# A change to a kernel

A Trainium2 kernel in raw Bass. Each change is traced through the code before it is run; then its result is given, and at the end why.

## The inputs

From the reference program:

~~~python
kernel_name = 'mk_hybrid_d1_jaxref_r8_3c020f'
~~~

The reference program's inputs, by name, type and shape:

~~~text
L0_attn_a_hidden_states: float32 [4, 512, 128]
L0_attn_a_rms1_w: float32 [128]
L0_attn_a_rms2_w: float32 [128]
L0_attn_a_in_proj_w: float32 [128, 512]
L0_attn_a_conv_w: float32 [256, 1, 4]
L0_attn_a_conv_b: float32 [256]
L0_attn_a_x_proj_w: float32 [256, 96]
L0_attn_a_dt_proj_w: float32 [64, 256]
L0_attn_a_dt_proj_b: float32 [256]
L0_attn_a_A_log: float32 [256, 16]
L0_attn_a_D_skip: float32 [256]
L0_attn_a_out_proj_w: float32 [256, 128]
L0_attn_a_router_w: float32 [128, 8]
L0_attn_a_Wg: float32 [8, 128, 512]
L0_attn_a_Wu: float32 [8, 128, 512]
L0_attn_a_Wd: float32 [8, 512, 128]
L0_attn_b_W_dq: float32 [64, 128]
L0_attn_b_W_uq: float32 [128, 64]
L0_attn_b_W_dkv: float32 [64, 128]
L0_attn_b_W_uk: float32 [128, 64]
L0_attn_b_W_uv: float32 [128, 64]
L0_attn_b_W_o: float32 [128, 128]
L0_ffn_w_gate: int32 [384, 128]
L0_ffn_w_up: int32 [384, 128]
L0_ffn_w_down: int32 [128, 384]
~~~

## The kernel

This version passes the check below. Parts that the changes do not touch are left out, as marked.

~~~python
from contextlib import ExitStack
import concourse.bass as bass
from concourse import mybir
F32 = mybir.dt.float32
BF16 = mybir.dt.bfloat16
F32R = mybir.dt.float32r
I32 = mybir.dt.int32
U32 = mybir.dt.uint32
ALU = mybir.AluOpType
ACT = mybir.ActivationFunctionType
AX = mybir.AxisListType.X
P = 128
EPS = 1e-5
NEG = -1.0e38
class Chain:
    def __init__(self, eng, sem):
        self.eng, self.sem, self.n = eng, sem, 0
    def link(self, ins):
        self.n += 1
        ins.then_inc(self.sem, 1)
        self.eng.wait_ge(self.sem, self.n)
def build(nc, x_in, rms1_w, rms2_w, in_proj_w, conv_w, conv_b, x_proj_w, dt_proj_w, dt_proj_b,
          A_log, D_skip, out_proj_w, router_w, Wg, Wu, Wd, W_dq, W_uq, W_dkv, W_uk, W_uv, W_o,
          w_gate, w_up, w_down, out):
    NB, L, D = x_in.shape
    NT = NB * L // P
    TB = L // P
    DI = in_proj_w.shape[1] // 2
    CT = DI // P
    NS = A_log.shape[1]
    DC = conv_w.shape[2]
    RK = dt_proj_w.shape[0]
    NE, _, FF = Wg.shape
    FT = FF // P
    HID = w_gate.shape[0]
    HT = HID // P
    QL, KVL = W_dq.shape[0], W_dkv.shape[0]
    NH, HS = 16, D // 16
    HG = 4
    HB = 2
    HL = HB * L
    QS = float(HS) ** -0.5
    DQ = 1.0 / 127.0
# ... lines 44 to 47 left out
    with ctx:
        def sb(name, shape, dt=F32):
            return ctx.enter_context(nc.sbuf_tensor(name, shape, dt))
        def sem(name):
            return ctx.enter_context(nc.semaphore(name))
        ps = ctx.enter_context(nc.psum_tensor("ps", [P, 8, 512], F32))
        def bank(k, n=1):
            return ps[:, k, :] if n == 1 else ps[:, k:k + n, :]
# ... lines 56 to 62 left out
        ident = sb("ident", [P, P])
# ... lines 64 to 80 left out
        ARENA = 32 * 1024
        arena = sb("arena", [P, ARENA])
        at = [0]
        LATE = 4 * CT * HL
        with nc.sbuf_tensor("late", [P, LATE], F32) as late:
# ... lines 86 to 89 left out
        x_lo = sb("x_lo", [P, NB, L], F32R)
        def late_carve(first, shape):
            n = 1
            for d in shape:
                n *= d
            names = " ".join(f"a{i}" for i in range(len(shape)))
            return late[:, first:first + n].rearrange(f"p ({names}) -> p {names}",
                                                      **{f"a{i}": d for i, d in enumerate(shape)})
        def carve(shape, dt=F32):
            n = 1
            for s in shape:
                n *= s
            words = n if dt != BF16 else n // 2
            a = arena[:, at[0]:at[0] + words]
            at[0] += words
            assert at[0] <= ARENA, at[0]
            if dt != F32:
                a = a.bitcast(dt)
            names = " ".join(f"a{i}" for i in range(len(shape)))
            if len(shape) == 1:
                return a
            return a.rearrange(f"p ({names}) -> p {names}", **{f"a{i}": s for i, s in enumerate(shape)})
# ... lines 112 to 130 left out
        dx = carve([CT, HL])
        dts = carve([HB, L])
        bc3 = carve([HL], BF16)
        scan_from = at[0]
        v = carve([HB, CT, L])
        u = carve([HB, CT, L])
        bcr = carve([HB, L])
        bcp = carve([HB, 2, L], BF16)
        v_to = at[0]
        at[0] = scan_from
        RING = 4
        dBx = late_carve(0, [RING, HL])
        hst = carve([2, HL])
        hC = carve([RING, HL])
        at[0] = max(at[0], v_to)
        wint = carve([3, HID], I32)
        wflt = carve([3, HID])
        adq, auq, adkv, auk, auv, ao = (carve([P]) for _ in range(6))
        auqT, aoT, aqqT, akT, av = (carve([P]) for _ in range(5))
        bs = carve([2, HL])
        at[0] = scan_from
        rmax = carve([NT, 8])
        ridx = carve([NT, 8], U32)
        req = carve([2, NT, NE])
        at[0] = moe_from
        sg = carve([2, L])
        hh = carve([2, FT, L])
        moe_to = at[0]
        at[0] = 0
        QR = 7 * HS
        MR = QR + 3
        SL = 3
# ... lines 163 to 217 left out
        s_pad = sem("attn_padding_ready")
        s_rs = sem("reciprocal_sum_ready")
        s_u = sem("softplus_log_ready")
        s_dl = sem("delta_ready")
        s_dx = sem("dx_ready")
        s_bps = sem("b_broadcast_done")
        s_cps = sem("c_broadcast_done")
        s_bs = sem("b_copied")
        s_da = sem("dA_ready")
        s_dbx = sem("dBx_ready")
        s_scan = sem("scan_done")
        s_hc = sem("hC_ready")
        s_ys = sem("y_summed")
        s_yg = sem("y_gated")
        s_op = sem("out_proj_done")
        s_r = sem("residual_ready")
        s_h2 = sem("h2_ready")
        s_tr2 = sem("h2_transposed")
        s_h2T = sem("h2T_ready")
        s_rt = sem("router_done")
        s_rx = sem("router_logits_copied")
        s_rs2 = sem("router_shifted")
        s_re = sem("router_exp")
        s_wt = sem("router_weights_ready")
        s_mw = [sem(f"expert_loaded{k}") for k in range(2)]
# ... lines 243 to 284 left out
        block = ctx.enter_context(nc.Block())
        def wait(eng, s, n):
            if not isinstance(n, int) or n > 0:
                eng.wait_ge(s, n)
        def tiles(b):
            return slice(TB * b, TB * b + TB)
        max_rows = bank(7).bitcast(BF16)[0:6 * (NH // 4), 0:L]
        def ffn_input(p, b):
            return (xT[:, 0, :], xT[:, 1, :], xE[:, 0:L], xT[:, 0, :])[b] if p else h2T[:, b, :]
        def o_bank(b, qt):
            return 6 if b == NB - 1 and qt % 2 else 7
        def tiles_of(h):
            return slice(2 * TB * h, 2 * TB * h + 2 * TB)
        def state_of(h, e, n):
            return (h * CT + e) * NS + n
        def mamba_in(h, c):
            return h2T[:, HB + c, :] if h else xT[:, c, :]
        loads = [(w1c[:, :], rms1_w.rearrange("(p o) -> p o", o=1)),
                 (w2c[:, :], rms2_w.rearrange("(p o) -> p o", o=1)),
                 (ipw[:, :], in_proj_w), (dtw[0:RK, :], dt_proj_w), (rw[:, :], router_w),
                 (convw[:, :, :], conv_w.rearrange("(e p) o k -> p e (o k)", p=P)),
                 (aneg[:, :, :], A_log.rearrange("(e p) n -> p e n", p=P)),
                 (opw[:, :, :], out_proj_w.rearrange("(e p) d -> p e d", p=P))]
        loads += [(dst[:, e:e + 1], src[e * P:e * P + P].rearrange("(p o) -> p o", o=1))
                  for e in range(CT) for dst, src in ((convb, conv_b), (dtb, dt_proj_b), (dsk, D_skip))]
        loads.append((xpw[:, :, :], x_proj_w.rearrange("(e p) n -> p e n", p=P)))
        def turn(rows, cols=P):
            turn.n += 1
            return ps[0:rows, (turn.n - 1) % 4, 0:cols]
        turn.n = 0
        prep = []
        for src, dst in ((0, wgT), (1, wuT), (2, None)):
# ... lines 317 to 329 left out
        NPREP = len(prep)
        turns = (((0, 0, 0), (0, 2, P)), ((1, 0, 0), (1, 2, P)), ((0, 1, 0), (1, 1, 2 * P)), ((0, 3, 0),), ((1, 3, 0),))
        TURNS = len(turns)
        PAIRS, UNITS, LAG = NH // 2, (NH // 4) * TB, 2
        HP = PAIRS // 2
        uses = {"qk": "qk_rest", "o_turn": "o_add"}
        PATTERN = (("maxima", 0, "use", "maxima", 1, "maxima", "values", "short"),
# ... lines 337 to 377 left out
        last = NB - 1
# ... lines 379 to 381 left out
        before = [[("f_turn", 0, 2), ("f_norm", 0, 3)], [("o_turn", last, 0), ("o_turn", last, 1)] + later]
# ... lines 383 to 391 left out
        def attend(parts, events):
            for name, *args in events:
                if name in parts:
                    parts[name](*args)
        @block.sync
        def _(sp):
# ... lines 398 to 400 left out
            for b in range(NB):
                sp.dma_start(x[:, tiles(b), :], xd[b]).then_inc(s_x[b], 16)
            sp.wait_ge(s_w, 16 * len(loads))
            for dst, src in (
                (wint[:, 0, :].rearrange("p (t d) -> p t d", t=HT), w_gate.rearrange("(t p) d -> p t d", p=P)),
# ... lines 406 to 409 left out
            ):
                sp.dma_start(dst, src).then_inc(s_aw, 16)
            with sp.Fori(0, NE // 2) as pair:
                e0 = pair * 2
# ... lines 414 to 427 left out
            def place_zeros(b):
                for r in range(2):
                    sp.dma_start(qq[64 * r + QR:64 * r + 64, b % SL, :, :],
                                 zeror[0:64 - QR, :].unsqueeze(1).to_broadcast([64 - QR, PAIRS, L])
                                 ).then_inc(s_qz[b], 16)
            def place(b, w, parts):
                g = b % SL
                for n, part in enumerate(((0, 0, 1, 0, 2, 1, 1), (0, 1, 0, 2, 0, 1, 2))[w]):
                    if part in parts:
                        for r in range(2):
                            rows = slice(64 * r + HS * n, 64 * r + HS * n + HS)
                            sp.dma_start(kz[rows, g, r, :, :] if w else qq[rows, g, :, :],
                                         qp[64 * r:64 * r + 64, w, part, :]).then_inc(s_qk[b][w], 16)
            def place_first(b, w):
                if b >= SL:
                    sp.wait_ge(s_s2, 2 * UNITS * (b - SL + 1))
                if w == 0 and b:
                    place_zeros(b)
                sp.wait_ge(s_qh, 2 * b + w + 1)
                place(b, w, (0,))
            def place_rest(b, w):
                sp.wait_ge(s_qp, 2 * (2 * b + w) + 2)
                place(b, w, (1, 2))
# ... lines 451 to 457 left out
        def _(pool):
            G = nc.gpsimd
# ... lines 460 to 478 left out
            def powers(col, width):
                asked[0] += 1
                pool.wait_ge(s_var, asked[0])
                G.tensor_tensor(small[:, 2, col:col + width], small[:, 1, col:col + width],
                                neghalf[:, col:col + width], ALU.pow).then_inc(s_rstd, 1)
            for h in range(HB):
                powers(2 * TB * h, 2 * TB)
                powers(2 * TB * h, 2 * TB)
            pool.wait_ge(s_aw, 16 * 9)
            G.tensor_copy(wflt[:, :, :], wint[:, :, :]).then_inc(s_wflt, 1)
            for h in range(HB):
                pool.wait_ge(s_dl, HB * h + 1)
                G.tensor_tensor(dx[:, :, 0:L], delta[:, :, 0:L], xc[:, :, 0:L], ALU.mult).then_inc(s_dx, 1)
                pool.wait_ge(s_dx, HB * h + HB)
                for e in range(CT):
                    for n in range(NS):
                        g = state_of(h, e, n)
                        pool.wait_ge(s_bs, g + 1)
                        wait(pool, s_scan, HB * (g - RING + 1))
                        G.tensor_tensor(dBx[:, g % RING, :], dx[:, e, :], bs[:, g % 2, :],
                                        ALU.mult).then_inc(s_dbx, 1)
                powers(2 * TB * h, 2 * TB)
            pool.wait_ge(s_op, NB)
            pool.wait_ge(s_wpc, NPREP)
            pool.wait_ge(s_wt, 1)
            ch.link(G.memset(vv[:, :, :, :, :].rearrange("p b t h w -> p (b t h) w"), 0.0))
            G.memset(vv[:, :, :, :, :].rearrange("p b t h w -> p (b t h) w")[:, :, HS:HS + 1],
                     1.0).then_inc(s_pad, 1)
            G.memset(onesr[:, :], 1.0)
            G.memset(zeror[:, :], 0.0).then_inc(s_pad, 1)
            G.memset(kz[:, :, :, :, :].rearrange("p g r j l -> p (g r j l)").bitcast(F32), 0.0).then_inc(s_pad, 1)
            def norm(b):
                powers(TB * b, TB)
            def add_output(b, qt):
                pool.wait_ge(s_yn, b * TB + qt + 1)
                G.tensor_tensor(x[:, TB * b + qt, :], x[:, TB * b + qt, :], yn[:, qt, :], ALU.add).then_inc(s_ya, 1)
            def split_qk(b, w):
                n = 2 * b + w
                pool.wait_ge(s_qr, n + 1)
                if b:
                    pool.wait_ge(s_qk[b - 1][w], 16 * 14)
                G.tensor_copy(qp[:, w, 1, :], qr[:, w, :]).then_inc(s_qp, 1)
                pool.wait_ge(s_qp, 2 * n + 1)
                G.tensor_tensor(qp[:, w, 2, :], qr[:, w, :], qp[:, w, 1, :], ALU.subtract).then_inc(s_qp, 1)
            def split_max(b, q):
                k, n = b % 2, 2 * b + q
                pool.wait_ge(s_mx, (2 * b + q + 1) * HP * TURNS)
                wait(pool, s_mt, n - 3)
                js = slice(HP * q, HP * q + HP)
                src, rest = nm[:, k, :, :, js], nr[:, k, :, :, js]
                first, second, third = (m3[:, k, q, :, :, c, :] for c in range(3))
                ch.link(G.tensor_copy(first, src))
                ch.link(G.tensor_tensor(rest, src, first, ALU.subtract))
                ch.link(G.tensor_copy(second, rest))
                G.tensor_tensor(third, rest, second, ALU.subtract).then_inc(s_m3, 1)
# ... lines 534 to 536 left out
        def _(act):
            S = nc.scalar
            ch = Chain(act, s_ach)
            for dst, src in loads:
                act.dma_start(dst, src).then_inc(s_w, 16)
            S.preload_act_table(ACT.Exp)
            act.wait_ge(s_w, 16 * len(loads))
            S.activation(aneg[:, :, :], aneg[:, :, :], ACT.Exp).then_inc(s_aexp, 1)
            def mamba_input(h, c, k):
                act.wait_ge(s_tr, HB * h + c + 1)
                S.activation(mamba_in(h, c), bank(k), ACT.Copy, scale=w1c[:, 0:1]).then_inc(s_xT, 1)
            for c in range(HB):
                mamba_input(0, c, c)
            def moe_input(h):
                for c in range(HB):
                    b = HB * h + c
                    act.wait_ge(s_tr2, b + 1)
                    S.activation(h2T[:, b, :], bank(4 + c), ACT.Copy, scale=w2c[:, 0:1]).then_inc(s_h2T, 1)
            def logits(h):
                act.wait_ge(s_rt, h + 1)
                S.copy(wtok[:, tiles_of(h), :],
                       ps[:, 7 * h, 0:2 * TB * NE].rearrange("p (t e) -> p t e", e=NE)).then_inc(s_rx, 1)
            for h in range(HB):
                if h:
                    act.wait_ge(s_op, HB * h)
                for c in range(HB):
                    b = HB * h + c
                    banks = ((2, 3, 4, 5), (6, 7, 0, 1))[c]
                    for e in range(CT):
                        act.wait_ge(s_ip, 4 * b + e + 1)
                        S.copy(xip[:, c, e, 4:4 + L], bank(banks[e])).then_inc(s_xi, 1)
                    for e in range(CT):
                        act.wait_ge(s_ip, 4 * b + 2 + e + 1)
# ... lines 570 to 584 left out
                for c in range(HB):
                    b = HB * h + c
                    act.wait_ge(s_pj, b + 1)
                    S.copy(dts[0:RK, c, :], ps[0:RK, (4, 0)[c], :]).then_inc(s_dts, 1)
                S.preload_act_table_set("natural_log_exp_and_others")
                for c in range(HB):
                    b = HB * h + c
                    act.wait_ge(s_v, b + 1)
                    ch.link(S.activation(u[:, c, :, :], u[:, c, :, :], ACT.Exp))
                    S.activation(u[:, c, :, :], u[:, c, :, :], ACT.Ln, bias=1.0).then_inc(s_u, 1)
                def copy_b(g):
                    act.wait_ge(s_bps, g + 1)
                    wait(act, s_dbx, g - 1)
                    S.copy(bs[:, g % 2, :].rearrange("p (c l) -> p c l", c=HB), bank(4, 2)).then_inc(s_bs, 1)
                def decay(g, e, n, c):
                    wait(act, s_scan, HB * (g - 1) + c + 1)
                    act.wait_ge(s_dl, HB * h + c + 1)
                    S.activation(bank(6 + c), delta[:, e, c * L:c * L + L], ACT.Exp,
                                 scale=aneg[:, e, n:n + 1]).then_inc(s_da, 1)
                first = state_of(h, 0, 0)
                copy_b(first)
                copy_b(first + 1)
                for e in range(CT):
                    for n in range(NS):
                        g = state_of(h, e, n)
                        decay(g, e, n, 0)
                        if g + 2 < first + CT * NS:
                            copy_b(g + 2)
                        decay(g, e, n, 1)
            for n, (src, _, _, _, dst, _) in enumerate(prep):
                act.wait_ge(s_wp, n + 1)
                if n in (NPREP - 2, NPREP - 6):
                    S.activation(dst.rearrange("p (r d j) -> p j r d", r=2, d=HS),
                                 src.rearrange("p (j r d) -> p j r d", r=2, d=HS), ACT.Copy,
                                 scale=QS if n == NPREP - 2 else 1.0).then_inc(s_wpc, 1)
                else:
                    S.copy(dst, src).then_inc(s_wpc, 1)
            moe_input(HB - 1)
            logits(HB - 1)
            act.wait_ge(s_rs2, 1)
            S.activation(wtok[:, :, :], wtok[:, :, :], ACT.Exp).then_inc(s_re, 1)
            S.preload_act_table(ACT.Silu)
            def turn(b):
                act.wait_ge(s_at, b + 1)
                wait(act, s_av, b)
                S.copy(xA[:, 0:L], bank(7)).then_inc(s_axT, 1)
            def first_part(b, w):
                act.wait_ge(s_aq, 2 * b + w + 1)
                if b:
                    act.wait_ge(s_qk[b - 1][w], 16 * 14)
                S.copy(qp[:, w, 0, :], bank(7)).then_inc(s_qh, 1)
            def vals(b):
                act.wait_ge(s_av, b + 1)
                act.wait_ge(s_pad, 3)
                S.copy(vv[:, b, :, :, 0:HS], bank(7).rearrange("p (t h d) -> p t h d", t=TB, d=HS)).then_inc(s_vv, 1)
            def place_max(b, q):
                n = 2 * b + q
                act.wait_ge(s_mt, n + 1)
                if b:
                    act.wait_ge(s_mp[b - 1][q], 32)
                S.copy(mrow[0:6 * HP, q, :], max_rows).then_inc(s_mr, 1)
                act.wait_ge(s_mr, n + 1)
                for r in range(2):
                    act.dma_start(qq[64 * r + QR:64 * r + MR, b % SL, HP * q:HP * q + HP, :],
                                  mrow[3 * HP * r:3 * HP * (r + 1), q, :]).then_inc(s_mp[b][q], 16)
            def exps(c, q):
                kt = c % TB
                if q == 0:
                    wait(act, s_pv, c - 1)
                act.wait_ge(s_s2, 2 * c + q + 1)
                S.activation(pt[:, c % 2, 2 * q:2 * q + 2, kt * P:L], ps[:, 2 * q:2 * q + 2, kt * P:L],
                             ACT.Exp).then_inc(s_ex, 1)
            def outputs(c):
                if c % TB == TB - 1:
                    b, n = c // UNITS, c // TB
                    act.wait_ge(s_pv, c + 1)
                    wait(act, s_ott, b * TB)
                    S.copy(ot[:, n % 4, :], bank(6)).then_inc(s_ot, 1)
            def f_turn(p, b):
                act.wait_ge(s_ft, p * NB + b + 1)
                S.copy(ffn_input(p, b), bank(6 + p)).then_inc(s_fxT, 1)
            parts = dict(f_turn=f_turn, turn=turn, qk=first_part, vals=vals, place_max=place_max, scores=exps, values=outputs)
            def experts(e0, more):
                for j in range(2 * NB):
                    for f in range(FT):
                        m = e0 * (NB * FT) + (j * FT + f)
                        act.wait_ge(s_g, m + 1)
                        act.wait_ge(s_hm, m + 1)
                        S.activation(sg[:, f % 2, :], bank(f % 2), ACT.Silu).then_inc(s_sg, 1)
                        if not more and (j, f) in in_moe:
                            attend(parts, in_moe[j, f])
# ... lines 676 to 678 left out
            def ffn(p):
                attend(parts, before[p])
                for b in range(NB):
                    for f in range(HT):
                        m = (p * NB + b) * HT + f
                        act.wait_ge(s_fg, m + 1)
                        wait(act, s_fh, m - 1)
                        S.activation(fsg[:, m % 2, :], bank(m % 2), ACT.Silu, scale=DQ).then_inc(s_fs, 1)
                        attend(parts, in_ffn[p].get((b, f), []))
# ... lines 688 to 693 left out
        def _(dve):
            V = nc.vector
            ch = Chain(dve, s_dch)
            count = {"var": 0}
            def moments(src, b, n=TB):
                t0 = TB * b
                for j in range(n):
                    last = V.bn_stats(stats[:, t0 + j, :], src[:, t0 + j, :])
                ch.link(last)
                for j in range(n):
                    last = V.bn_aggr(mv[:, t0 + j, :], stats[:, t0 + j, :])
                ch.link(last)
            def power(n):
                count["var"] += 1
                n.then_inc(s_var, 1)
                dve.wait_ge(s_rstd, count["var"])
            def normalise(dst, src, t, rcol):
                return V.tensor_scalar(dst, src, mv[:, t, 0:1], rcol, ALU.subtract, ALU.mult)
            for c in range(HB):
# ... lines 713 to 738 left out
            dve.wait_ge(s_const, 2)
            dve.wait_ge(s_w, 16 * len(loads))
            dve.wait_ge(s_aexp, 1)
            V.tensor_scalar(aneg[:, :, :], aneg[:, :, :], -1.0, None, ALU.mult)
# ... lines 743 to 750 left out
            def split_input(b):
                dve.wait_ge(s_h2T, b + 1)
                ch.link(V.tensor_copy(x_hi[:, b, :], h2T[:, b, :]))
                V.tensor_tensor(x_lo[:, b, :], h2T[:, b, :], x_hi[:, b, :].bitcast(F32),
                                ALU.subtract).then_inc(s_hs, 1)
            def split_expert(e, k):
                dve.wait_ge(s_mw[k], (e - k) * 24 + 48)
                w, hi, lo = (a[:, k, 0:2, :].rearrange("p w f -> p (w f)") for a in (moew, w_hi, w_lo))
                V.tensor_copy(hi, w).then_inc(s_wh, 1)
                dve.wait_ge(s_wh, e + 1)
                V.tensor_tensor(lo, w, hi.bitcast(F32), ALU.subtract).then_inc(s_ws, 1)
            input_norm(1)
            for h in range(HB):
                for c in range(HB):
                    b = HB * h + c
                    dve.wait_ge(s_xi, 2 * b + 2)
                    acc = v[:, c, 1, :]
                    V.tensor_scalar(acc, xip[:, c, 1, 1:1 + L], convw[:, 1, 0:1], None, ALU.mult).then_inc(s_cc, 1)
                    for k in range(1, DC):
                        dve.wait_ge(s_cc, (DC - 1) * b + k)
                        V.scalar_tensor_tensor(acc, xip[:, c, 1, 1 + k:1 + k + L], convw[:, 1, k:k + 1], acc,
                                               ALU.mult, ALU.add).then_inc(s_cd if k == DC - 1 else s_cc, 1)
                for c in range(HB):
                    b = HB * h + c
# ... lines 775 to 785 left out
                for c in range(HB):
# ... lines 787 to 791 left out
                    V.scalar_tensor_tensor(u[:, c, :, :], v[:, c, :, :], -1.0, v[:, c, :, :],
                                           ALU.mult, ALU.min).then_inc(s_v, 1)
                for c in range(HB):
                    b = HB * h + c
                    dve.wait_ge(s_u, b + 1)
                    V.scalar_tensor_tensor(delta[:, :, c * L:c * L + L], v[:, c, :, :], 0.0, u[:, c, :, :],
                                           ALU.max, ALU.add).then_inc(s_dl, 1)
                dve.wait_ge(s_dl, HB * h + HB)
                V.tensor_tensor(dx[:, :, L:HL], delta[:, :, L:HL], xc[:, :, L:HL], ALU.mult).then_inc(s_dx, 1)
                def scan(g, c):
                    cs = slice(c * L, c * L + L)
                    dve.wait_ge(s_da, HB * g + c + 1)
                    if c == 0:
                        dve.wait_ge(s_dbx, g + 1)
                    wait(dve, s_hc, g - 1)
                    V.tensor_tensor_scan(hst[:, g % 2, cs], bank(6 + c), dBx[:, g % RING, cs], 0.0,
                                         ALU.mult, ALU.add).then_inc(s_scan, 1)
                def weigh(g):
                    dve.wait_ge(s_cps, g + 1)
                    dve.wait_ge(s_scan, HB * g + HB)
                    wait(dve, s_ys, g - RING + 1)
                    V.tensor_tensor(hC[:, g % RING, :].rearrange("p (c l) -> p c l", c=HB),
                                    hst[:, g % 2, :].rearrange("p (c l) -> p c l", c=HB),
                                    bank(2, 2), ALU.mult).then_inc(s_hc, 1)
                def gate(e):
                    dve.wait_ge(s_ys, state_of(h, e, NS))
                    V.tensor_tensor(zs[:, e, :].rearrange("p (c l) -> p c l", c=HB), bank(0, 2),
                                    zs[:, e, :].rearrange("p (c l) -> p c l", c=HB), ALU.mult).then_inc(s_yg, 1)
                for e in range(CT):
                    for n in range(NS):
                        g = state_of(h, e, n)
                        scan(g, 0)
                        if e or n:
                            weigh(g - 1)
                        if e and n == 1:
                            gate(e - 1)
                        scan(g, 1)
                weigh(state_of(h, CT, -1))
                if h == HB - 1:
                    split_expert(0, 0)
                gate(CT - 1)
                for c in range(HB):
                    b = HB * h + c
                    dve.wait_ge(s_op, b + 1)
                    V.tensor_tensor(r[:, tiles(b), :], bank(4 + c).rearrange("p (j d) -> p j d", j=TB),
# ... lines 837 to 870 left out
            ch.link(V.tensor_tensor(req[:, 0], req[:, 0], req[:, 1], ALU.add))
            V.tensor_tensor(wtok[:, :, :], wtok[:, :, :], req[:, 0], ALU.mult).then_inc(s_wt, 1)
            split_input(3)
            dve.wait_ge(s_wt, 1)
            def experts(e0, more):
                def hidden(j, f):
                    m = e0 * (NB * FT) + (j * FT + f)
                    dve.wait_ge(s_sg, m + 1)
                    dve.wait_ge(s_u2, m + 1)
                    if f == 0:
                        dve.wait_ge(s_dn, e0 * NB + j + 7)
                    V.tensor_tensor(hh[:, j % 2, f, :], sg[:, f % 2, :], bank(2 + f % 2), ALU.mult).then_inc(s_hm, 1)
                def add(j):
                    b = j % NB
                    dve.wait_ge(s_dn, e0 * NB + j + 9)
                    for t in range(TB):
                        last = V.scalar_tensor_tensor(r[:, TB * b + t, :], ps[:, 4 + j % 2, t * P:t * P + P],
                                                      wtok[:, TB * b + t, bass.ds(e0 + j // NB, 1)],
                                                      r[:, TB * b + t, :], ALU.mult, ALU.add)
                    last.then_inc(s_acc, 1)
# ... lines 891 to 904 left out
            def layernorm_start(b):
                sl = slice(TB * b, TB * b + TB)
                moments(x, b)
                count["var"] += 1
                V.tensor_scalar(small[:, 1, sl], mv[:, sl, 1], EPS, None, ALU.add).then_inc(s_var, 1)
            def layernorm_end(b, k, done):
                dve.wait_ge(s_rstd, count["var"])
                for j in range(TB):
                    t = TB * b + j
                    last = normalise(nb[:, k, j, :], x[:, t, :], t, small[:, 2, t:t + 1])
                last.then_inc(done, 1)
            turned = [(s_tr2, NB)]
            def norm(b):
                dve.wait_ge(s_fa, b + 1)
                layernorm_start(b)
            def f_norm(p, b):
                if p == 0:
                    dve.wait_ge(s_acc, 2 + (NE - 1) * NB + b + 1)
                    ch.link(V.tensor_tensor(x[:, tiles(b), :], x[:, tiles(b), :], r[:, tiles(b), :], ALU.add))
                else:
                    dve.wait_ge(s_ya, TB * (b + 1))
                layernorm_start(b)
            def normalise_block(b):
                dve.wait_ge(*turned[0])
                layernorm_end(b, b % 2, s_an)
                turned[0] = (s_at, b + 1)
            def f_normalise(p, b):
                dve.wait_ge(*turned[0])
                layernorm_end(b, b % 2, s_fn)
                turned[0] = (s_ft, p * NB + b + 1)
            def rest_part(b, w):
                dve.wait_ge(s_qh, 2 * b + w + 1)
                wait(dve, s_qp, 2 * (2 * b + w - 2) + 2)
                V.tensor_tensor(qr[:, w, :], bank(7), qp[:, w, 0, :], ALU.subtract).then_inc(s_qr, 1)
            def maxima(b, j, n):
                m = (b * PAIRS + j) * TURNS + n
                dve.wait_ge(s_s1, m + 1)
                if b >= 2 and j == n == 0:
                    dve.wait_ge(s_m3, 2 * b - 2)
                wait(dve, s_mx, m - 1)
                for r, qt, col in turns[n]:
                    w = (qt + 1) * P
# ... lines 947 to 951 left out
            def finish(b, qt):
                n = b * TB + qt + 1
                dve.wait_ge(s_ott, n)
                o = bank(o_bank(b, qt)).rearrange("p (h w) -> p h w", w=32)
                V.reciprocal(rs[:, qt, :], o[:, :, HS]).then_inc(s_rs, 1)
                dve.wait_ge(s_rs, n)
                wait(dve, s_ya, n - TB)
                V.tensor_tensor(yn[:, qt, :].rearrange("p (h d) -> p h d", d=HS), o[:, :, 0:HS],
                                rs[:, qt, :].unsqueeze(2).to_broadcast([P, NH, HS]), ALU.mult).then_inc(s_yn, 1)
# ... lines 961 to 964 left out
            def ffn(p):
                def hid(b, f):
                    m = (p * NB + b) * HT + f
                    dve.wait_ge(s_fs, m + 1)
                    dve.wait_ge(s_fu, m + 1)
                    if f == 0:
                        wait(dve, s_fd, p * NB + b - 1)
                    V.tensor_tensor(fhh[:, b % 2, f, :], fsg[:, m % 2, :], bank(2 + m % 2), ALU.mult).then_inc(s_fh, 1)
                def add(b):
                    q = p * NB + b
                    dve.wait_ge(s_fd, q + 1)
                    V.scalar_tensor_tensor(x[:, tiles(b), :], bank(4 + b % 2).rearrange("p (j d) -> p j d", j=TB),
                                           DQ * DQ, x[:, tiles(b), :], ALU.mult, ALU.add).then_inc(s_fa, 1)
                attend(parts, before[p])
                for b in range(NB):
# ... lines 980 to 990 left out
        def _(pe):
            T = nc.tensor
            def mm(o, l, rr, start=True, stop=True):
                return T.matmul(o, l, rr, start=start, stop=stop)
            pe.wait_ge(s_const, 2)
            def turn_input(h, c, k):
                pe.wait_ge(s_nb, HB * h + c + 1)
                for j in range(TB):
                    last = T.transpose(ps[:, k, j * P:j * P + P], nb[:, c, j, :], ident[:])
                last.then_inc(s_tr, 1)
            for c in range(HB):
                turn_input(0, c, c)
            def prepare():
                pe.wait_ge(s_wflt, 1)
                pe.wait_ge(s_aw, 16 * 9)
                for n, (o, l, rr, turned, _, need) in enumerate(prep):
                    wait(pe, s_wpc, max(need, n - 3))
                    (T.transpose(o, l, rr) if turned else mm(o, l, rr)).then_inc(s_wp, 1)
                pe.wait_ge(s_wpc, NPREP)
            def turn_h2(h):
                for c in range(HB):
                    b = HB * h + c
                    pe.wait_ge(s_h2, b + 1)
                    for j in range(TB):
                        last = T.transpose(ps[:, 4 + c, j * P:j * P + P], nb[:, c, j, :], ident[:])
                    last.then_inc(s_tr2, 1)
            def router(h):
                pe.wait_ge(s_h2T, HB * h + HB)
                for c in range(HB):
                    for j in range(TB):
                        t = c * TB + j
                        last = mm(ps[:, 7 * h, t * NE:t * NE + NE], h2T[:, HB * h + c, j * P:j * P + P], rw[:])
                last.then_inc(s_rt, 1)
            pe.wait_ge(s_w, 16 * len(loads))
            pe.wait_ge(s_dconst, 1)
            for h in range(HB):
# ... lines 1027 to 1029 left out
                for c in range(HB):
                    banks = ((2, 3, 4, 5), (6, 7, 0, 1))[c]
                    for m in range(4):
                        mm(bank(banks[m]), ipw[:, m * P:m * P + P], mamba_in(h, c)).then_inc(s_ip, 1)
                for c in range(HB):
                    b = HB * h + c
# ... lines 1036 to 1062 left out
                for c in range(HB):
                    b = HB * h + c
                    pe.wait_ge(s_dts, b + 1)
                    for e in range(CT):
                        mm(bank((2, 6)[c] + e), dtw[0:RK, e * P:e * P + P], dts[0:RK, c, :]).then_inc(s_dtp, 1)
                pe.wait_ge(s_v, HB * h + HB)
                pe.wait_ge(s_bc3, HB * h + HB)
                def row(n):
                    return sel[0:96, n, :]
                def spread_b(g):
                    n = g % NS
                    wait(pe, s_bs, g)
                    for c in range(HB):
                        last = mm(bank(4 + c), row(n), bc3[0:96, c * L:c * L + L])
                    last.then_inc(s_bps, 1)
                def spread_c(g):
                    n = g % NS
                    for c in range(HB):
                        last = mm(bank(2 + c), row(n + NS), bc3[0:96, c * L:c * L + L])
                    last.then_inc(s_cps, 1)
                def skip(e):
                    for c in range(HB):
                        mm(bank(c), dskd[:, e, :], xc[:, e, c * L:c * L + L], stop=False)
                def ysum(g):
                    for c in range(HB):
                        last = mm(bank(c), ident[:], hC[:, g % RING, c * L:c * L + L], start=False,
                                  stop=(g % NS == NS - 1))
                    last.then_inc(s_ys, 1)
                first, end = state_of(h, 0, 0), state_of(h, CT, 0)
                spread_b(first)
                spread_c(first)
                skip(0)
                spread_b(first + 1)
                spread_b(first + 2)
                for g in range(first, end):
                    if g > first:
                        pe.wait_ge(s_hc, g)
                        spread_c(g)
                    if g + 3 < end:
                        spread_b(g + 3)
                    if g > first:
                        if (g - 1) % NS == 0 and g - 1 > first:
                            pe.wait_ge(s_yg, 2 * h + 1)
                            skip(1)
                        ysum(g - 1)
                pe.wait_ge(s_hc, end)
                ysum(end - 1)
                pe.wait_ge(s_yg, 2 * h + 2)
                for c in range(HB):
                    for j in range(TB):
                        for e in range(CT):
                            last = mm(ps[:, 4 + c, j * P:j * P + P], zs[:, e, c * L + j * P:c * L + j * P + P],
                                      opw[:, e, :], start=(e == 0), stop=(e == CT - 1))
                    last.then_inc(s_op, 1)
            prepare()
            pe.wait_ge(s_r, NB)
            turn_h2(HB - 1)
            router(HB - 1)
            def experts(e0, more):
                def gate_up(j, f):
                    k, b = j // NB, j % NB
                    m = e0 * (NB * FT) + (j * FT + f)
                    fs = slice(f * P, f * P + P)
                    if k == f == 0:
                        pe.wait_ge(s_hs, b + 1)
                    pe.wait_ge(s_hm, m + 1)
                    for i, done in enumerate((s_g, s_u2)):
                        o = bank(2 * i + f % 2)
                        mm(o, w_hi[:, k, i, fs], x_hi[:, b, :], True, False)
                        mm(o, w_hi[:, k, i, fs], x_lo[:, b, :], False, False)
                        mm(o, w_lo[:, k, i, fs], x_hi[:, b, :], False, True).then_inc(done, 1)
                def down(j):
                    k = j // NB
                    pe.wait_ge(s_hm, e0 * (NB * FT) + (j * FT + FT + 2))
                    pe.wait_ge(s_acc, e0 * NB + j + 1)
                    for t in range(TB):
                        for f in range(FT):
                            last = mm(ps[:, 4 + j % 2, t * P:t * P + P], hh[:, j % 2, f, t * P:t * P + P],
                                      moew[:, k, 2, f * P:f * P + P], start=(f == 0), stop=(f == FT - 1))
                    last.then_inc(s_dn, 1)
# ... lines 1143 to 1153 left out
            def bank7(reader, count):
                for s, n in bank7_read[0]:
                    pe.wait_ge(s, n)
                bank7_read[0] = list(zip(reader, count))
            def turn(b):
                pe.wait_ge(s_an, b + 1)
                bank7((s_axT,), (b + 1,))
                for j in range(TB):
                    last = T.transpose(ps[:, 7, j * P:j * P + P], nb[:, b % 2, j, :], ident[:])
                last.then_inc(s_at, 1)
            def qk(b, w):
                bank7((s_qh, s_qr), (2 * b + w + 1,) * 2)
                pe.wait_ge(s_axT, b + 1)
                mm(bank(7), (wqq, mT)[w][:], xA[:, 0:L]).then_inc(s_aq, 1)
            def vals(b):
                bank7((s_vv,), (b + 1,))
                for j in range(TB):
                    last = mm(ps[:, 7, j * P:j * P + P], xA[:, j * P:j * P + P], vx[:])
                last.then_inc(s_av, 1)
            def maxima(b, j, n):
                if j == n == 0:
                    for w in range(2):
                        pe.wait_ge(s_qk[b][w], 16 * 14)
                    pe.wait_ge(s_qz[b], 32)
                m = (b * PAIRS + j) * TURNS + n
                wait(pe, s_mx, m - 1)
                for r, qt, col in turns[n]:
                    w = (qt + 1) * P
                    last = mm(ps[:, 4 + m % 2, col:col + w], qq[:, b % SL, j, qt * P:qt * P + P],
                              kz[:, b % SL, r, j, 0:w])
                last.then_inc(s_s1, 1)
            def place_max(b, q):
                n = 2 * b + q
                pe.wait_ge(s_m3, n + 1)
                bank7((s_mr,), (n + 1,))
                for qt in range(TB):
                    last = T.transpose(max_rows[:, qt * P:qt * P + P],
                                       m3[:, b % 2, q, qt, :, :, :].rearrange("p r c j -> p (r c j)"), identb[:])
                last.then_inc(s_mt, 1)
            def scores(c, q):
                b, u, kt = c // UNITS, c // TB % 4, c % TB
                if c % (UNITS // 2) == 0 and q == 0:
                    pe.wait_ge(s_mp[b][u // 2], 32)
                wait(pe, s_ex, 2 * (c - 1) + q + 1)
                for r in range(2):
                    mm(ps[:, 2 * q + r, kt * P:L], kz[:, b % SL, r, 2 * u + q, kt * P:kt * P + P],
                       qq[:, b % SL, 2 * u + q, kt * P:L], stop=False)
                for r in range(2):
                    last = mm(ps[:, 2 * q + r, kt * P:kt * P + P], identb[:], kmask[:], start=False)
                last.then_inc(s_s2, 1)
            def values(c):
                b, u, kt = c // UNITS, c // TB % 4, c % TB
                pe.wait_ge(s_ex, 2 * c + 2)
                if kt == 0:
                    wait(pe, s_ot, c // TB)
                for g in range(4):
                    last = mm(ps[32 * g:32 * g + 32, 6, kt * P:L], vv[:, b, kt, 4 * u + g, :],
                              pt[:, c % 2, g, kt * P:L], start=(kt == 0), stop=(kt == TB - 1))
                last.then_inc(s_pv, 1)
            def finish(b, qt):
                pe.wait_ge(s_ot, 4 * (b + 1))
                if o_bank(b, qt) == 7:
                    bank7((s_yn,), (b * TB + qt + 1,))
                elif qt > 1:
                    pe.wait_ge(s_yn, b * TB + qt - 1)
                for u in range(4):
                    last = T.transpose(ps[:, o_bank(b, qt), u * P:u * P + P], ot[:, u, qt * P:qt * P + P], ident[:])
                last.then_inc(s_ott, 1)
            def f_turn(p, b):
                pe.wait_ge(s_fn, p * NB + b + 1)
                if p:
                    bank7((s_fxT,), (p * NB + b + 1,))
                else:
                    wait(pe, s_fxT, b)
                for j in range(TB):
                    last = T.transpose(ps[:, 6 + p, j * P:j * P + P], nb[:, b % 2, j, :], ident[:])
                last.then_inc(s_ft, 1)
# ... lines 1231 to 1237 left out
                def gate_up(b, f):
                    m = (p * NB + b) * HT + f
                    wait(pe, s_fh, m - 1)
                    mm(bank(m % 2), wgT[:, f * P:f * P + P], ffn_input(p, b)).then_inc(s_fg, 1)
                    mm(bank(2 + m % 2), wuT[:, f * P:f * P + P], ffn_input(p, b)).then_inc(s_fu, 1)
                def down(b):
                    q = p * NB + b
                    pe.wait_ge(s_fh, q * HT + HT)
                    if q == 0:
                        pe.wait_ge(s_acc, 2 + NE * NB)
                    wait(pe, s_fa, q - 1)
                    for t in range(TB):
                        for f in range(HT):
                            last = mm(ps[:, 4 + b % 2, t * P:t * P + P], fhh[:, b % 2, f, t * P:t * P + P],
                                      wdT[:, f, :], start=(f == 0), stop=(f == HT - 1))
                    last.then_inc(s_fd, 1)
# ... lines 1254 to 1268 left out
_INS = ["hidden_states", "rms1_w", "rms2_w", "in_proj_w", "conv_w", "conv_b", "x_proj_w", "dt_proj_w",
        "dt_proj_b", "A_log", "D_skip", "out_proj_w", "router_w", "Wg", "Wu", "Wd"]
_INS = ["L0_attn_a_" + n for n in _INS] + ["L0_attn_b_" + n for n in
                                           ("W_dq", "W_uq", "W_dkv", "W_uk", "W_uv", "W_o")]
_INS += ["L0_ffn_" + n for n in ("w_gate", "w_up", "w_down")]
_SHAPE = (4, 512, 128)
def kernel(**inputs):
# ... lines 1276 to 1281 left out
    for name in _INS:
        a = _np.ascontiguousarray(inputs[name])
        arrays[f"in_{name}"] = a
        args.append(nc.dram_tensor(f"in_{name}", a.shape, _mybir.dt.from_np(a.dtype), kind="ExternalInput").ap())
    out = nc.dram_tensor("out_0", _SHAPE, _mybir.dt.float32, kind="ExternalOutput").ap()
# ... lines 1287 to 1290 left out
~~~

## The check

Each version is built for the chip and then run in the instruction-level simulator with its race detector on. The run must end, and the outputs must be finite and agree with the reference within bounds. A version can fail by a data race, a semaphore race, a deadlock, NaN or inf, wrong values, a read of memory that it has not written, or a refusal by the build. The simulator fills memory that was never written with NaN and refuses most reads of bytes that still belong to an earlier tile.

## Change 1, to the kernel above

~~~diff
--- before.py
+++ after.py
@@ -140,8 +140,11 @@
         at[0] = scan_from
         RING = 4
         dBx = late_carve(0, [RING, HL])
-        hst = carve([2, HL])
+        HST = 4
+        hst = carve([HST, HL])
         hC = carve([RING, HL])
+        cp = late_carve(RING * HL, [HL])
+        hCp = late_carve(RING * HL + HL, [2, HL])
         at[0] = max(at[0], v_to)
         wint = carve([3, HID], I32)
         wflt = carve([3, HID])
@@ -227,6 +230,8 @@
         s_dbx = sem("dBx_ready")
         s_scan = sem("scan_done")
         s_hc = sem("hC_ready")
+        s_cp = sem("c_copied")
+        s_hp = sem("hC_on_pool_ready")
         s_ys = sem("y_summed")
         s_yg = sem("y_gated")
         s_op = sem("out_proj_done")
@@ -297,6 +302,19 @@
             return slice(2 * TB * h, 2 * TB * h + 2 * TB)
         def state_of(h, e, n):
             return (h * CT + e) * NS + n
+        ON_POOL, POOL_LAG, SUM_LAG = (1, 4, 7, 10), 3, 5
+        on_pool = [g for g in range(HB * CT * NS) if g % NS in ON_POOL]
+        on_dve = [g for g in range(HB * CT * NS) if g % NS not in ON_POOL]
+        sums = []
+        for g in range(HB * CT * NS):
+            if g - SUM_LAG in on_pool:
+                sums.append(g - SUM_LAG)
+            if g in on_dve:
+                sums.append(g)
+        def pool_count(g):
+            return len([p for p in on_pool if p <= g])
+        def dve_count(g):
+            return len([d for d in on_dve if d <= g])
         def mamba_in(h, c):
             return h2T[:, HB + c, :] if h else xT[:, c, :]
         loads = [(w1c[:, :], rms1_w.rearrange("(p o) -> p o", o=1)),
@@ -497,6 +515,14 @@
                         wait(pool, s_scan, HB * (g - RING + 1))
                         G.tensor_tensor(dBx[:, g % RING, :], dx[:, e, :], bs[:, g % 2, :],
                                         ALU.mult).then_inc(s_dbx, 1)
+                        p = g - POOL_LAG
+                        if p in on_pool:
+                            m = pool_count(p)
+                            pool.wait_ge(s_cp, m)
+                            pool.wait_ge(s_scan, HB * p + HB)
+                            if m > 2:
+                                pool.wait_ge(s_ys, sums.index(on_pool[m - 3]) + 1)
+                            G.tensor_tensor(hCp[:, m % 2, :], hst[:, p % HST, :], cp[:, :], ALU.mult).then_inc(s_hp, 1)
                 powers(2 * TB * h, 2 * TB)
             pool.wait_ge(s_op, NB)
             pool.wait_ge(s_wpc, NPREP)
@@ -601,6 +627,10 @@
                     act.wait_ge(s_dl, HB * h + c + 1)
                     S.activation(bank(6 + c), delta[:, e, c * L:c * L + L], ACT.Exp,
                                  scale=aneg[:, e, n:n + 1]).then_inc(s_da, 1)
+                def copy_c(g):
+                    act.wait_ge(s_cps, g + 1)
+                    wait(act, s_hp, pool_count(g) - 1)
+                    S.copy(cp[:, :].rearrange("p (c l) -> p c l", c=HB), bank(2, 2)).then_inc(s_cp, 1)
                 first = state_of(h, 0, 0)
                 copy_b(first)
                 copy_b(first + 1)
@@ -611,6 +641,8 @@
                         if g + 2 < first + CT * NS:
                             copy_b(g + 2)
                         decay(g, e, n, 1)
+                        if g - 1 in on_pool:
+                            copy_c(g - 1)
             for n, (src, _, _, _, dst, _) in enumerate(prep):
                 act.wait_ge(s_wp, n + 1)
                 if n in (NPREP - 2, NPREP - 6):
@@ -803,15 +835,21 @@
                     dve.wait_ge(s_da, HB * g + c + 1)
                     if c == 0:
                         dve.wait_ge(s_dbx, g + 1)
-                    wait(dve, s_hc, g - 1)
-                    V.tensor_tensor_scan(hst[:, g % 2, cs], bank(6 + c), dBx[:, g % RING, cs], 0.0,
+                    if g >= HST:
+                        if g - HST in on_pool:
+                            dve.wait_ge(s_hp, pool_count(g - HST))
+                        else:
+                            dve.wait_ge(s_hc, dve_count(g - HST))
+                    V.tensor_tensor_scan(hst[:, g % HST, cs], bank(6 + c), dBx[:, g % RING, cs], 0.0,
                                          ALU.mult, ALU.add).then_inc(s_scan, 1)
                 def weigh(g):
                     dve.wait_ge(s_cps, g + 1)
                     dve.wait_ge(s_scan, HB * g + HB)
-                    wait(dve, s_ys, g - RING + 1)
-                    V.tensor_tensor(hC[:, g % RING, :].rearrange("p (c l) -> p c l", c=HB),
-                                    hst[:, g % 2, :].rearrange("p (c l) -> p c l", c=HB),
+                    d = on_dve.index(g)
+                    if d >= RING:
+                        dve.wait_ge(s_ys, sums.index(on_dve[d - RING]) + 1)
+                    V.tensor_tensor(hC[:, d % RING, :].rearrange("p (c l) -> p c l", c=HB),
+                                    hst[:, g % HST, :].rearrange("p (c l) -> p c l", c=HB),
                                     bank(2, 2), ALU.mult).then_inc(s_hc, 1)
                 def gate(e):
                     dve.wait_ge(s_ys, state_of(h, e, NS))
@@ -821,7 +859,7 @@
                     for n in range(NS):
                         g = state_of(h, e, n)
                         scan(g, 0)
-                        if e or n:
+                        if (e or n) and g - 1 in on_dve:
                             weigh(g - 1)
                         if e and n == 1:
                             gate(e - 1)
@@ -1084,8 +1122,15 @@
                     for c in range(HB):
                         mm(bank(c), dskd[:, e, :], xc[:, e, c * L:c * L + L], stop=False)
                 def ysum(g):
+                    if g in on_pool:
+                        m = pool_count(g)
+                        pe.wait_ge(s_hp, m)
+                        src = hCp[:, m % 2, :]
+                    else:
+                        pe.wait_ge(s_hc, dve_count(g))
+                        src = hC[:, on_dve.index(g) % RING, :]
                     for c in range(HB):
-                        last = mm(bank(c), ident[:], hC[:, g % RING, c * L:c * L + L], start=False,
+                        last = mm(bank(c), ident[:], src[:, c * L:c * L + L], start=False,
                                   stop=(g % NS == NS - 1))
                     last.then_inc(s_ys, 1)
                 first, end = state_of(h, 0, 0), state_of(h, CT, 0)
@@ -1096,7 +1141,10 @@
                 spread_b(first + 2)
                 for g in range(first, end):
                     if g > first:
-                        pe.wait_ge(s_hc, g)
+                        if g - 1 in on_pool:
+                            pe.wait_ge(s_cp, pool_count(g - 1))
+                        else:
+                            pe.wait_ge(s_hc, dve_count(g - 1))
                         spread_c(g)
                     if g + 3 < end:
                         spread_b(g + 3)
@@ -1104,8 +1152,12 @@
                         if (g - 1) % NS == 0 and g - 1 > first:
                             pe.wait_ge(s_yg, 2 * h + 1)
                             skip(1)
-                        ysum(g - 1)
-                pe.wait_ge(s_hc, end)
+                        if g - 1 - SUM_LAG in on_pool:
+                            ysum(g - 1 - SUM_LAG)
+                        if g - 1 in on_dve:
+                            ysum(g - 1)
+                if end - 1 - SUM_LAG in on_pool:
+                    ysum(end - 1 - SUM_LAG)
                 ysum(end - 1)
                 pe.wait_ge(s_yg, 2 * h + 2)
                 for c in range(HB):
~~~

### Trace

1. Hunks in order.
- Carve: `hst` goes from 2 to `HST = 4` slots in the arena. `cp` takes late words from `RING * HL`, and `hCp` takes two slots from `RING * HL + HL`.
- Semaphores: `s_cp`, `s_hp`.
- Helpers: `on_pool`, `on_dve`, `sums`, two counts.
- Pool: a product for state g-3 into `hCp[m % 2]`.
- ScalarE: `copy_c`, banks 2-3 to `cp`, after `decay(g, e, n, 1)`.
- VectorE: `scan` waits for state g-4; `weigh` only for DVE states, with `hC` indexed by `d % RING`.
- PE: `ysum` picks its source and wait; `spread_c` waits on `s_cp` or `s_hc`; pool sums are delayed by 5.

2. Sizes. L is 512, HB is 2 and HL is 1024. D is 128. `bc3[0:96]` with 2·NS rows in three parts gives NS = 16. `ps[0:RK, (4, 0)[c], :]` and the four in-projection banks fit CT = 2. So g runs 0..63, with pool states 1, 4, 7, 10 in each group of 16.

3. Late space. LATE = 4·2·1024 = 8192 words. `dBx` is 0..4095, `cp` 4096..5119 and `hCp` 5120..7167, so all are in bounds. Tensors placed over `late` are in lines left out (86-89), and other late carves may be in lines left out too, so a second owner of 4096..7167 cannot be excluded or shown.

4. Arena. `v` 2048, `u` 2048, `bcr` 1024 and `bcp` 1024 words gave `v_to` = scan_from + 6144. Old `hst` + `hC` was also 6144; new is 4096 + 4096 = 8192. `at[0] = max(...)` therefore moves `wint`, `wflt`, the `a*` tensors and `bs` up by 2048 words. The assert against 32768 cannot be summed, because scan_from is left out.

5. Does the larger `hst` now clobber `u`, or `hC` clobber something live? DVE itself reads `v` and `u` for both c before any scan. `hC` lies over `bcr`/`bcp` and fresh words; `weigh` waits on `s_cps`, which PE raises after `s_bc3`. For the second half, `gate(CT - 1)` waits `s_ys >= 32`, so every product has been read before DVE rewrites `v`. Closed.

6. Sum order. `sums` for one group is 0,2,3,5,1,6,8,4,9,11,7,12,13,14,10,15. PE at trip g first does `ysum(g - 1 - SUM_LAG)`, then `ysum(g - 1)`, so trip 7 does 1 then 6, and trip 16 does 10 then 15. After the half, `end - 1 - 5` = 26 is a pool state and is summed before 31. All 16 states of a group are in before the next group's `skip(1)` at g-1 = 16. `gate(0)` waits `s_ys >= 16`, which is exactly that group. The `stop` flag is on state 15, still last. Values and counts agree.

7. Banks 2-3. `spread_c(g)` waits `s_cp` pool_count(g-1) or `s_hc` dve_count(g-1). For g = 2 it needs `s_cp >= 1`; for g = 3, `s_hc >= 2` (states 0 and 2). The reader of state g-1 has finished before the overwrite. `copy_c(1)` waits `s_cps >= 2`, and `weigh(0)` finished before `spread_c(1)`, so ScalarE and VectorE do not meet in one bank. At the half boundary state 31 is a DVE state, waited on inside `ysum(31)`: dve_count(31) = 24. The removed `pe.wait_ge(s_hc, end)` is thus replaced.

8. `cp` is single. `copy_c(4)` waits `s_hp >= 1`, the product of state 1. The product waits `s_cp >= m`. With the second copy held until `s_hp` is 1, count m can only mean copy m. Sound.

9. `hst` ring. `scan(5)` writes slot 1 and waits `s_hp >= 1`; `scan(6)` waits `s_hc` dve_count(2) = 2; `scan(62)` waits `s_hp >= pool_count(58)` = 16. The pool product waits `s_scan >= 2p + 2`. Scans finish in order, since the Trainium skill's TensorE page calls the VectorE queue strict FIFO. Both sides are ordered.

10. `hCp` ring. m = 3 (state 7) reuses slot 1 and waits `sums.index(1) + 1` = 5; the fifth sum is state 1. m = 16 (state 58) reuses slot 0 and waits for on_pool[13], state 52, which used m = 14. PE reads `m % 2` after `s_hp >= m`. Correct.

11. `hC` ring. d = 4 (state 6) waits `s_ys >= 1`, state 0. d = 8 (state 12) waits for state 6, index 5, so 6. d = 47 (state 63) waits for on_dve[43] = 59, count 58. PE uses the same `on_dve.index(g) % RING`. Correct.

12. Is there a cycle? Take g = 5, with state 4 on Pool. PE trip 5 waits `s_cp >= 2`. ScalarE reaches `copy_c(4)` after `copy_b(7)`, which needs `spread_b(7)` (PE trip 4) and `s_dbx >= 6`. Pool reaches `dBx(5)` after the product of state 1, which needs `copy_c(1)` (ScalarE trip 2) and scan 1. `decay(5, .., 1)` needs `scan(4, 1)`, whose bound is state 0. No edge returns to PE trip 5.

13. Further in: Pool trip 26 makes product 23 and waits for the sum of 17, done in PE trip 23. That trip needs `s_bs >= 26`, from ScalarE trip 23, which needs `s_dbx >= 24`, already issued in Pool trip 23. The last pool product of a half is made at trip 29 of 31, so none is skipped. No cycle is found.

14. Operands. The Pool product reads and writes only SBUF; PSUM banks 2-3 are read by ScalarE, which the Trainium skill's PSUM page allows. Shapes are [128, 1024] throughout, and the copy's two-bank view matches `copy_b`. The matmul source is fp32 SBUF, 512 wide.

15. End of the scan phase. `split_expert(0, 0)` follows `weigh(63)`, which proves only 58 sums; the sum of 58 is the 63rd. If expert slot 0 of `w_hi` or `w_lo` reached late words 5120..6143, it could race with PE reading `hCp[0]`. With FF = 512 and those two tensors first, they would cover 0..4095 only. Their placement is left out. `split_input` calls other than the last are left out too; one after `s_op` would be safe.

16. Weighing: the protocol closes at every traced count. The riskiest new access is `hCp`/`cp` in the late space beside the expert splits. Reuse within the scan is closed by `pool.wait_ge(s_ys, sums.index(on_pool[m - 3]) + 1)`; its neighbours in `late` stay unprinted. With no fault shown in printed lines, the forecast is a pass, held back by that placement and the arena sum.

Verdict before the run: it passes the check (chance of passing: 70 in 100).

### Result

The version passed the check. It also gave the right result on a Trainium2 chip.

## Why change 1 passed

A near version deadlocked:

~~~text
DeadlockException: Deadlock detected!
simulate(): machine quiescent with 54 timeline(s) still parked — deadlock:
  core 0 I-1102: parked on SemWait { wait: SyncWait { sync_type: semaphore, id: 150, ant_name: Some("out_proj_done"), wait_mode: sem_ge_imm, wait_value: Some(2), wait_reg: None }, receive_overhead_ns: 4 }
  core 0 I-2787: parked on SemWait { wait: SyncWait { sync_type: semaphore, id: 148, ant_name: Some("y_summed"), wait_mode: sem_ge_imm, wait_value: Some(32), wait_reg: None }, receive_overhead_ns: 7 }
[cut]
~~~

From that version to this one:

~~~diff
--- before.py
+++ after.py
@@ -1157,4 +1157,6 @@
                         if g - 1 in on_dve:
                             ysum(g - 1)
+                if end - 1 - SUM_LAG in on_pool:
+                    ysum(end - 1 - SUM_LAG)
                 ysum(end - 1)
                 pe.wait_ge(s_yg, 2 * h + 2)
~~~

The easiest place to break is the end of a half. Pool states are summed five states late: `if g - 1 - SUM_LAG in on_pool:` runs with g-1 at most 30 in the first half, so it reaches only state 25. The next half starts at `g > first` with g-1 = 32 and looks at state 27. State 26 (26 % 16 = 10, in `ON_POOL`) would never be summed, nor would 58 in the second half.

`if end - 1 - SUM_LAG in on_pool:` with `ysum(end - 1 - SUM_LAG)` closes that gap, 31 - 5 = 26, before `ysum(end - 1)` sets `stop`. The first half then makes 32 increments of `s_ys`.

The near version lacks those two lines and makes 31. Its message shows a wait on "y_summed" for 32, likely `gate(1)`: `dve.wait_ge(s_ys, state_of(h, e, NS))`. PE then gets no second `s_yg` and issues no output projection, so "out_proj_done" never reaches 2, likely ScalarE's `act.wait_ge(s_op, HB * h)` at h = 1. The rule comes from the code: a counted wait needs every increment it counts. The message confirms it.

Inside the loop, the waits on `s_ys` that guard the `hC` and `hCp` rings take their counts from `sums`, which lists the same delayed order that PE follows.

The trace in hindsight. The forecast was right. Step 6 decided it: it traced `ysum` of state 26 before 31 and the 16 sums per group. Steps 7 to 13 recount correctly.

Step 15 is false where it says `weigh(63)` "proves only 58 sums". It also waits `s_cps >= 64`; PE issues `spread_c(63)` after `ysum(61)`, the 61st sum, and the Trainium skill's TensorE page says matmuls complete in program order. So 61 sums are proved. The sum of 58 is indeed the 63rd and stays unproved there.

Steps 3, 4 and 15 rested on left-out placements. The pass settles that the build accepted the arena size and that the simulator reported no race over the late space. The separate chip run gave the right result.

To carry over. When a loop is changed to consume some items a fixed number of trips late, list the items still pending at the last trip of each outer pass, and match the total of increments against every wait on that counter.
